# A change to a kernel

A Trainium2 kernel in Tile. Each change is traced through the code before it is run; then its result is given, and at the end why.

## The inputs

From the reference program:

~~~python
kernel_name = 'mk_sandwich_d1_jaxref_r4_d6f964'
~~~

The reference program's inputs, by name, type and shape:

~~~text
L0_attn_x: float32 [4, 1024, 256]
L0_attn_ln1_g: float32 [256]
L0_attn_ln1_b: float32 [256]
L0_attn_wq: float32 [256, 256]
L0_attn_wk: float32 [256, 256]
L0_attn_wv: float32 [256, 256]
L0_attn_wo: float32 [256, 256]
L0_attn_bo: float32 [256]
L0_attn_ln2_g: float32 [256]
L0_attn_ln2_b: float32 [256]
L0_attn_w_ff1: float32 [256, 1024]
L0_attn_b_ff1: float32 [1024]
L0_attn_w_ff2: float32 [1024, 256]
L0_attn_b_ff2: float32 [256]
L0_attn_w_d: float32 [256, 256]
L0_attn_b_d: float32 [256]
L0_ffn_norm_w: float32 [256]
L0_ffn_w1: float32 [1024, 256]
L0_ffn_w3: float32 [1024, 256]
L0_ffn_w2: float32 [256, 1024]
L0_ffn_gate_w: float32 [8, 256]
L0_ffn_a1: float32 [8, 16, 256]
L0_ffn_b1: float32 [8, 1024, 16]
L0_ffn_a3: float32 [8, 16, 256]
L0_ffn_b3: float32 [8, 1024, 16]
L0_ffn_a2: float32 [8, 16, 1024]
L0_ffn_b2: float32 [8, 256, 16]
~~~

## The kernel

This version passes the check below. Parts that the changes do not touch are left out, as marked.

~~~python
from contextlib import ExitStack
import concourse.bass as bass
import concourse.tile as tile
from concourse import mybir
from concourse.masks import make_identity, make_upper_triangular
from concourse._compat import with_exitstack
F32 = mybir.dt.float32
U32 = mybir.dt.uint32
I32 = mybir.dt.int32
AF = mybir.ActivationFunctionType
ALU = mybir.AluOpType
AX = mybir.AxisListType
P = 128
D = 256
DC = D // P
HEADS, DH = 4, 64
FF = 1024
FC = FF // P
E, R = 8, 16
SCALING = 2.0
QK_SCALE = DH ** -0.25
NB, NTOK = 4, 1024
TB = 4
HT = TB // 2
BLK = TB * P
BPB = NTOK // BLK
NBLK = NB * BPB
HALF = P // 2
QUOTA = (4 * BLK, BLK, BLK)
REST = sum(QUOTA)
ROWS = REST + NBLK * BLK - min(QUOTA) + P
RW = 262
R_LO, R_HI, R_W, R_ID, R_SC, R_SH = range(D, D + 6)
ORDER = (
# ... lines 35 to 38 left out
V_LN1G, V_LN1B, V_LN2G, V_LN2B, V_BFF2, V_NORM, V_BFF1 = 0, 2, 4, 6, 8, 10, 12
# ... lines 40 to 63 left out
):
    nc = tc.nc
    PSUM = bass.MemoryType.PSUM
    wp = ctx.enter_context(tc.tile_pool(name="wp", bufs=1))
    sm = ctx.enter_context(tc.tile_pool(name="sm", bufs=2))
    xp = ctx.enter_context(tc.tile_pool(name="xp", bufs=3))
    sp = ctx.enter_context(tc.tile_pool(name="sp", bufs=2))
    bp = ctx.enter_context(tc.tile_pool(name="bp", bufs=1))
    x1p = ctx.enter_context(tc.tile_pool(name="x1p", bufs=2))
    gp = ctx.enter_context(tc.tile_pool(name="gp", bufs=4))
    qp = ctx.enter_context(tc.tile_pool(name="qp", bufs=2))
    mp1 = ctx.enter_context(tc.tile_pool(name="mp1", bufs=1))
    mp2 = ctx.enter_context(tc.tile_pool(name="mp2", bufs=2))
    ps = ctx.enter_context(tc.tile_pool(name="ps", bufs=2, space=PSUM))
    phh = ctx.enter_context(tc.tile_pool(name="phh", bufs=2, space=PSUM))
    pyy = ctx.enter_context(tc.tile_pool(name="pyy", bufs=1, space=PSUM))
    dr = ctx.enter_context(tc.tile_pool(name="dr", bufs=1, space=bass.MemoryType.DRAM))
    rows = dr.tile([ROWS, RW], F32, tag="rows", name="rows")
    kept = dr.tile([NBLK * BLK, RW], F32, tag="kept", name="kept")
    ident = wp.tile([P, P], F32, tag="ident", name="ident")
    make_identity(nc, ident)
    ones = wp.tile([P, P], F32, tag="ones", name="ones")
    nc.gpsimd.memset(ones, 1.0)
    neghalf = wp.tile([P, 2 * TB], F32, tag="neghalf", name="neghalf")
    nc.gpsimd.memset(neghalf, -0.5)
    eidx = wp.tile([P, E, R], F32, tag="eidx", name="eidx")
# ... lines 90 to 92 left out
    eidx_b = eidx_f.unsqueeze(1).to_broadcast([P, TB, P])
    eidx_h = eidx_f.rearrange("p (h r) -> p h r", h=2)
    before = wp.tile([P, P], F32, tag="before", name="before")
    make_upper_triangular(nc, before, 1.0, diag=False)
    quota = wp.tile([P, 3, HT], F32, tag="quota", name="quota")
    second = wp.tile([P, 3, HT], F32, tag="second", name="second")
    origin = wp.tile([P, 3, HT], F32, tag="origin", name="origin")
# ... lines 100 to 103 left out
    full = wp.tile([P, 2 * BPB, 3], F32, tag="full", name="full")
    wants = sorted({(after, n) for _, _, after, n in ORDER if any(n)})
    for k, (_, n) in enumerate(wants):
        for c in range(3):
            nc.gpsimd.memset(full[:, k, c : c + 1], float(n[c]))
    count = wp.tile([P, 3], F32, tag="count", name="count")
    short = wp.tile([P, 3], F32, tag="short", name="short")
    nc.gpsimd.memset(count, 0.0)
    nc.gpsimd.memset(short, 0.0)
    number = wp.tile([P, TB], F32, tag="number", name="number")
    nc.gpsimd.iota(number, pattern=[[1, TB]], base=0, channel_multiplier=TB,
                   allow_small_or_imprecise_dtypes=True)
    flank = wp.tile([P, 2], F32, tag="flank", name="flank")
    nc.gpsimd.memset(flank[0:HALF, 0:1], -1.0)
    nc.gpsimd.memset(flank[0:HALF, 1:2], 1.0)
    nc.gpsimd.memset(flank[HALF:P, 0:1], 1.0)
    nc.gpsimd.memset(flank[HALF:P, 1:2], 0.0)
    cbds = []
    for c in range(DC):
        t = wp.tile([P, P], F32, tag=f"cbd{c}", name=f"cbd{c}")
        nc.gpsimd.memset(t, 0.0)
        cbds.append(t)
    xts = {}
    def tokens(ap, i):
        return ap[i * BLK : (i + 1) * BLK, :].rearrange("(p t) d -> p t d", t=TB)
    def load_x(i):
        xt = xp.tile([P, TB, RW], F32, tag="x", name=f"x_{i}")
        nc.sync.dma_start(out=xt[:, :, 0:D], in_=tokens(x, i))
        xts[i] = xt
    def load_w(eng, src, shape, name, pattern=None, **kw):
        t = wp.tile(shape, F32, tag=name, name=name)
        eng.dma_start(out=t, in_=src.rearrange(pattern, **kw) if pattern else src)
        return t
# ... lines 137 to 143 left out
    wff2_s = mp1.tile([P, FC, D], F32, tag="actA", name="wff2_s")
# ... lines 145 to 153 left out
    b3_s = load_w(nc.sync, b3, [P, FF], "b3_s")
    a2_s = load_w(nc.sync, a2, [P, FC, P], "a2_s", "(c p) f -> p c f", p=P)
    w2_s = load_w(nc.sync, w2, [P, FC, D], "w2_s", "(c p) f -> p c f", p=P)
    b2_s = load_w(nc.sync, b2, [P, D], "b2_s")
    none = mp1.tile([P, BLK], F32, tag="kz", name="none")
    nc.gpsimd.memset(none, float(NBLK * BLK))
    nc.sync.dma_start(
        out=rows[0 : NBLK * BLK, :].rearrange("(p n) d -> p n d", p=P),
        in_=none[:, 0:RW].unsqueeze(1).to_broadcast([P, NBLK * TB, RW]),
    )
    free = {"V": 0.0, "A": 0.0, "G": 0.0}
    pe, idle = [0.0], [0.0]
    homes = [(ps, "ps"), (ps, "ps"), (phh, "ph"), (phh, "ph"), (pyy, "py")]
    slots, last = [0.0] * len(homes), [0]
    def now():
        return pe[0] / 2400.0 + idle[0]
    def plan(engine, cost, after):
        free[engine] = max(free[engine], now(), after) + cost
        return free[engine] + 0.1
    def V(cost, after=0.0):
        return plan("V", cost, after)
    def A(cost, after=0.0):
        return plan("A", cost, after)
    def G(cost, after=0.0):
        return plan("G", cost, after)
    def calm():
        return free["V"] - 0.5
    def psum(name):
        last[0] = slots.index(min(slots))
        slots[last[0]] = 1e9
        pool, tag = homes[last[0]]
        if tag == "ps":
            return ps.tile([P, BLK], F32, tag=tag, name=name)
        return pool.tile([P, 2, BLK], F32, tag=tag, name=name)[:, 0, :]
    def read_out(end, slot=None):
        slots[last[0] if slot is None else slot] = end
        return end
    def blk(shape, tag, name):
        return bp.tile(shape, F32, tag=tag, name=name)
    def small(shape, tag, name, bufs=None):
        return sm.tile(shape, F32, tag=tag, name=name, **({"bufs": bufs} if bufs else {}))
    def mm(out_, lhsT, rhs, start, stop, **kw):
        pe[0] += 4 * max(rhs.shape[-1], 64) * min(lhsT.shape[0], lhsT.shape[-1], P) // P
        nc.tensor.matmul(out_, lhsT=lhsT, rhs=rhs, start=start, stop=stop, **kw)
    def flip(out_, in_):
        pe[0] += 2 * P
        nc.tensor.transpose(out_, in_, ident)
    def vcol(v, c):
        return vec[:, v + c : v + c + 1]
    def tiles(name, n=TB):
        return (small([P, n, 6], "st", f"st_{name}", 8),
                small([P, n, 2], f"mv{name[:2]}", f"mv_{name}", 6))
    def stats(t, st, mv, js, after=0.0, o=0):
        for j in js:
            nc.vector.bn_stats(out=st[:, j - o, :], in_=t[:, j, 0:D])
            nc.vector.bn_aggr(out=mv[:, j - o, :], in_=st[:, j - o, :])
            end = V(0.57, after)
        return end
    def rsqrt(mv, eps, name, after=0.0):
        n = mv.shape[1]
        a = small([P, n], "rsa", f"rsa_{name}", 8)
        r = small([P, n], "rs", f"rs_{name}", 8)
        nc.vector.tensor_scalar(a, mv[:, :, 1], eps, None, ALU.add)
        nc.gpsimd.tensor_tensor(r, a, neghalf[:, 0:n], ALU.pow)
        return a, r, G(1.1, V(0.15, after))
    def rsqrt2(mv, eps, eps2, name, tag, after=0.0):
        n = mv.shape[1]
        a = small([P, 2, n], "r2a", f"r2a_{name}", 6)
        q = small([P, n], "r2q", f"r2q_{name}", 6)
        r = small([P, 2, n], tag, f"r2_{name}", 6)
        nc.vector.tensor_scalar(a[:, 0, :], mv[:, :, 1], eps, None, ALU.add)
        nc.vector.reciprocal(q, a[:, 0, :])
        nc.vector.tensor_tensor(q, q, mv[:, :, 1], ALU.mult)
        nc.vector.tensor_scalar(a[:, 1, :], q, eps2, None, ALU.add)
        nc.gpsimd.tensor_tensor(
            r.rearrange("p a t -> p (a t)"), a.rearrange("p a t -> p (a t)"),
            neghalf[:, 0 : 2 * n], ALU.pow,
        )
        return r, G(1.1 if n < TB else 1.65, V(0.6, after))
    def less_mean(mv, r, name):
        m = small([P, mv.shape[1]], "lm", f"lm_{name}", 8)
        nc.vector.scalar_tensor_tensor(m, mv[:, :, 0], -1.0, r, ALU.mult, ALU.mult)
        return m, V(0.15)
    def normalize(dst, src, mv, r, lm, lm_end, who, o=0):
        ends = []
        for k, w in enumerate(who):
            j = o + k
            if w == "V":
# ... lines 242 to 253 left out
    def transposed(src, name, evacuate):
        for c in range(DC):
            pt = psum(f"pt_{name}_{c}")
            for j in range(TB):
                flip(pt[:, j * P : (j + 1) * P], src[:, j, c * P : (c + 1) * P])
            evacuate(c, pt)
            end = read_out(A(0.7, now() + 0.2))
            yield end if c == DC - 1 else 0.0
    wff2d_s = wp.tile([P, FC, D], F32, tag="wff2d", name="wff2d")
    bff1_s = wp.tile([P, FC], F32, tag="bff1", name="bff1")
    cs_s = wp.tile([P, D], F32, tag="cs", name="cs")
# ... lines 265 to 285 left out
    def prepare_ff():
# ... lines 287 to 289 left out
        wff2T = mp1.tile([P, DC, FF], F32, tag="actB", name="wff2T")
# ... lines 291 to 335 left out
    def front(i):
        b, h = divmod(i, BPB)
        def new(what, shape):
            pool, tag = {
                "z": (x1p, "x1"), "hT": (bp, "h2T"), "q": (mp1, "copy"), "k0": (gp, "g"),
                "k1": (gp, "g"),
            }[what] if i == 1 else (bp, what)
            return pool.tile(shape, F32, tag=tag, name=f"{what}_{i}")
# ... lines 344 to 359 left out
        hT = new("hT", [P, DC, BLK])
        def to_h(c, pt):
            nc.scalar.activation(
                hT[:, c, :], pt, AF.Identity, bias=vcol(V_LN1B, c), scale=vcol(V_LN1G, c)
            )
        yield from transposed(z, f"h{i}", to_h)
        q = new("q", [P, TB, D])
        for jj in range(0, TB, 2):
# ... lines 368 to 434 left out
        qT = qp.tile([P, DC, BLK], F32, tag="qT", name=f"qT_{i}")
        qTs[i] = qT
        def to_q(c, pt):
            nc.scalar.copy(qT[:, c, :], pt)
        for _ in transposed(q, f"q{i}", to_q):
            yield 0.0
        kt = new("q", [P, TB, D])
        for jj in range(0, TB, 2):
# ... lines 443 to 456 left out
        if h == 0:
            kz = mp1.tile([P, DC, D], F32, tag="kz", name=f"kz_{b}")
# ... lines 459 to 471 left out
        zk = mix = mp1.tile([P, DC, D], F32, tag="mix", name=f"mix_{b}")
        pt = psum(f"pzk_{b}")
# ... lines 474 to 502 left out
    def middle(i):
        xt, qT, mix = xts[i], qTs[i], mixes[i // BPB]
        mv, r = norms[i]
        x1 = x1p.tile([P, TB, D], F32, tag="x1", name=f"x1_{i}")
# ... lines 507 to 509 left out
        for jj in range(0, TB, 2):
# ... lines 511 to 531 left out
        h2T = blk([P, DC, BLK], "h2T", f"h2T_{i}")
        def to_h2(c, pt):
            nc.scalar.copy(h2T[:, c, :], pt)
        yield from transposed(x1, f"h2_{i}", to_h2)
        yield lambda: i > 0 or once.done
        y = x1
        W = BLK // 2
        for hf in range(2):
            ts = slice(hf * W, (hf + 1) * W)
            gs = []
            for fp in range(FC // 2):
                pf = psum(f"pf_{i}_{hf}_{fp}")
                g = gp.tile([P, BLK], F32, tag="g", name=f"g_{i}_{hf}_{fp}")
# ... lines 545 to 590 left out
    def tail(i, hf, y, mv, e):
# ... lines 592 to 594 left out
        _, r, e = rsqrt(mv, 1e-5, f"y_{u}", e)
# ... lines 596 to 610 left out
        W = BLK // 2
        gT = mp1.tile([P, DC, W], F32, tag="gT", name=f"gT_{u}")
        pt = psum(f"pt_t{u}")
# ... lines 614 to 631 left out
        at = sm.tile([P, HT, 8], U32, tag="at", name=f"at_{u}")
# ... lines 633 to 638 left out
        nc.scalar.activation(th, th, AF.Tanh, scale=0.5)
# ... lines 640 to 645 left out
        kind = small([P, 3, HT], "kind", f"kind_{u}")
# ... lines 647 to 671 left out
        V(0.4)
        row = small([P, 3, HT], "row", f"row_{u}")
        nc.vector.tensor_tensor(row, rank, second, ALU.is_ge)
        nc.vector.scalar_tensor_tensor(row, row, 256.0, rank, ALU.mult, ALU.add)
        nc.vector.tensor_tensor(row, row, origin, ALU.add)
        over = small([P, 3, HT], "over", f"over_{u}")
        past = small([P, 3, HT], "past", f"past_{u}")
        nc.vector.tensor_tensor(over, rank, quota, ALU.is_ge)
        nc.vector.tensor_tensor(past, rank, quota, ALU.subtract)
        nc.vector.tensor_scalar(past, past, 0.0, None, ALU.max)
        rest = small([P, HT], "rest", f"rest_{u}")
        nc.vector.tensor_reduce(rest, past.rearrange("p c t -> p t c"), AX.X, ALU.add)
        nc.vector.tensor_scalar(rest, rest, float(REST), None, ALU.add)
        nc.vector.tensor_tensor(past, rest.unsqueeze(1).to_broadcast([P, 3, HT]), row, ALU.subtract)
        nc.vector.tensor_tensor(past, past, over, ALU.mult)
        nc.vector.tensor_tensor(row, row, past, ALU.add)
        nc.vector.tensor_tensor(row, row, kind, ALU.mult)
        nc.vector.tensor_reduce(rest, row.rearrange("p c t -> p t c"), AX.X, ALU.add)
        to = sm.tile([P, HT], I32, tag="to", name=f"to_{u}")
        nc.vector.tensor_copy(to, rest)
        e = V(1.6)
        for j in range(HT):
            scatter(rows, to[:, j : j + 1], xt[:, o + j, :], ROWS - 1, "rows")
        nc.sync.dma_start(out=tokens(kept, i)[:, ts, :], in_=xt[:, ts, :])
        stored[i] = stored.get(i, 0) + 1
        if stored[i] == 2:
            routed[i] = G(2.2, e) + 3.0
            for k, (after, _) in enumerate(wants):
                if after == i:
                    lack = small([P, 3], "lack", f"lack_{i}")
                    nc.vector.tensor_tensor(lack, count, full[:, k, :], ALU.is_lt)
                    nc.vector.tensor_tensor(short, short, lack, ALU.max)
                    V(0.15)
        else:
            G(2.2, e)
    def normed(dst, row, end, js=range(TB)):
        ends = []
        for j in js:
            sc, sh = row[:, j, R_SC : R_SC + 1], row[:, j, R_SH : R_SH + 1]
            if j % 2 == 0:
                nc.vector.tensor_scalar(dst[:, j, :], row[:, j, 0:D], sc, sh, ALU.mult, ALU.add)
                ends.append(V(0.41, end))
            else:
                nc.scalar.activation(dst[:, j, :], row[:, j, 0:D], AF.Identity, bias=sh, scale=sc)
                ends.append(A(0.6, end))
        return max(ends)
    def scatter(dst, at, src, last_row, group):
        ins = nc.gpsimd.indirect_dma_start(
            out=dst[:, :], out_offset=bass.IndirectOffsetOnAxis(ap=at, axis=0), in_=src,
            in_offset=None, bounds_check=last_row, oob_is_err=False,
        ).ins
        if group in groups:
            tc.declare_no_dep(ins, group=group, reason="no two of these rows are the same")
        groups.add(group)
        tc.add_to_no_dep_group(group, ins)
    groups = set()
    moe, taken, ended = {}, set(), set()
    def prepare(n, kind, src):
        row = sp.tile([P, TB, RW], F32, tag="row", name=f"row_{n}")
        nc.sync.dma_start(out=row, in_=src)
        yield now() + 3.0
        u0 = mp2.tile([P, 2, BLK], F32, tag="u0", name=f"u0_{n}")
        t = u0.rearrange("p a n -> p (a n)").rearrange("p (t d) -> p t d", d=D)
        e = normed(t, row, 0.0)
        to = sm.tile([P, TB], I32, tag="back", name=f"back_{n}")
        nc.vector.tensor_scalar(to, row[:, :, R_ID], 0.0, float(NBLK * BLK), ALU.max, ALU.min)
        V(0.15)
        yield e
        tT = mp2.tile([P, DC, BLK], F32, tag="tT", name=f"tT_{n}")
        def to_t(c, pt):
            nc.scalar.activation(tT[:, c, :], pt, AF.Copy, scale=vcol(V_NORM, c))
        yield from transposed(t, f"s{n}", to_t)
        yield calm()
        m0 = mp2.tile([P, BLK], F32, tag="m0", name=f"m0_{n}")
        m1 = mp2.tile([P, BLK], F32, tag="m1", name=f"m1_{n}")
        wt = mp2.tile([P, BLK], F32, tag="wt", name=f"wt_{n}")
        sel = m1.rearrange("p (t r) -> p t r", r=P)
        if kind == "LU":
            for j in range(TB):
                nc.vector.tensor_tensor(
                    sel[:, j, :].rearrange("p (h r) -> p h r", h=2), eidx_h,
                    row[:, j, R_LO : R_HI + 1].unsqueeze(2).to_broadcast([P, 2, HALF]),
                    ALU.is_equal,
                )
                e = V(0.24)
        elif kind == "H":
            for k in range(2):
                for j in range(2):
                    nc.vector.tensor_tensor(
                        sel[:, 2 * k + j, :].rearrange("p (h r) -> p h r", h=2), eidx_h,
                        row[:, j : TB : 2, R_LO + k : R_LO + k + 1].to_broadcast([P, 2, HALF]),
                        ALU.is_equal,
                    )
                    e = V(0.24)
        else:
            nc.vector.tensor_tensor(
                sel, eidx_b, row[:, :, R_LO : R_LO + 1].to_broadcast([P, TB, P]), ALU.is_equal
            )
            e = V(0.69)
        yield e
        pm = psum(f"pm_{n}")
        for j in range(TB):
            flip(pm[:, j * P : (j + 1) * P], sel[:, j, :])
        nc.scalar.activation(m0, pm, AF.Copy, scale=SCALING)
        e = read_out(A(0.6, now() + 0.2))
        yield 0.0
        if kind == "G":
            nc.vector.tensor_tensor(
                sel, eidx_b, row[:, :, R_HI : R_HI + 1].to_broadcast([P, TB, P]), ALU.is_equal
            )
            yield V(0.69)
            pm = psum(f"pm1_{n}")
            for j in range(TB):
                flip(pm[:, j * P : (j + 1) * P], sel[:, j, :])
            nc.scalar.activation(m1, pm, AF.Copy, scale=SCALING)
            e = read_out(A(0.6, now() + 0.2))
            yield 0.0
        def weights():
            pm = psum(f"pmw_{n}")
            for j in range(TB):
                flip(pm[:, j * P : (j + 1) * P], row[:, j, R_W : R_W + 1].to_broadcast([P, P]))
            nc.scalar.copy(wt, pm)
            if kind == "LU":
                nc.scalar.activation(m1, pm, AF.Identity, bias=flank[:, 1:2], scale=flank[:, 0:1])
                A(0.6, now() + 0.2)
            elif kind == "H":
                nc.scalar.copy(m1[0:HALF, 0 : BLK // 2], pm[0:HALF, 0 : BLK // 2])
                nc.scalar.copy(m1[HALF:P, 0 : BLK // 2], pm[HALF:P, BLK // 2 : BLK])
                A(0.8, now() + 0.2)
            return read_out(A(0.6, now() + 0.2))
        us = [u0]
        if kind == "LU":
            w = weights()
            yield max(e, calm())
            nc.gpsimd.tensor_tensor(m1, m1, m0, ALU.mult)
            G(1.3, w)
            for a in range(2):
                pu = psum(f"pu_{n}_{a}")
                for c in range(DC):
                    mm(pu, a13_s[:, c, a * P : (a + 1) * P], tT[:, c, :], c == 0, c == DC - 1)
                nc.vector.tensor_tensor(u0[:, a, :], pu, m0, ALU.mult)
                e = read_out(V(0.69, now() + 0.2))
                yield 0.0
        elif kind == "H":
            yield max(e, calm())
            dm = wt
            nc.vector.tensor_tensor(
                dm[:, 0 : BLK // 2], m0[:, BLK // 2 : BLK], m0[:, 0 : BLK // 2], ALU.subtract
            )
            V(0.4)
            pu = psum(f"pu_{n}")
            for a in range(2):
                for c in range(DC):
                    for h in range(2):
                        r = slice(h * HALF, (h + 1) * HALF)
                        mm(pu[r, a * 256 : (a + 1) * 256],
                           a13_s[:, c, a * P + h * HALF : a * P + (h + 1) * HALF],
                           tT[:, c, h * 256 : (h + 1) * 256], a == 0 and c == 0,
                           a == 1 and c == DC - 1, skip_group_check=True)
            for k, m in enumerate((m0, dm)):
                nc.vector.tensor_tensor(
                    u0[:, k, :].rearrange("p (a n) -> p a n", a=2),
                    pu.rearrange("p (a n) -> p a n", a=2),
                    m[:, 0 : BLK // 2].unsqueeze(1).to_broadcast([P, 2, BLK // 2]), ALU.mult,
                )
                e = V(0.69, now() + 0.2)
            read_out(e)
        else:
            yield max(e, calm())
            dm = wt
            nc.vector.tensor_tensor(dm, m1, m0, ALU.subtract)
            V(0.69)
            us.append(mp1.tile([P, 2, BLK], F32, tag="copy", name=f"u1_{n}"))
            for a in range(2):
                pu = psum(f"pu_{n}_{a}")
                for c in range(DC):
                    mm(pu, a13_s[:, c, a * P : (a + 1) * P], tT[:, c, :], c == 0, c == DC - 1)
                nc.vector.tensor_tensor(us[a][:, 0, :], pu, m0, ALU.mult)
                nc.vector.tensor_tensor(us[a][:, 1, :], pu, dm, ALU.mult)
                e = read_out(V(1.38, now() + 0.2))
                yield 0.0
        if kind != "LU":
            weights()
        moe[n] = (row, to, tT, m0, m1, wt, us, e)
    W13 = ((w1_s, b1_s), (w3_s, b3_s))
    def experts(n, kind):
        row, to, tT, m0, m1, wt, us, ready = moe[n]
        halves = [mp1.tile([P, FC // 2, BLK], F32, tag=t, name=f"{t}_{n}") for t in ("actA", "actB")]
        low, high = slice(0, HALF), slice(HALF, P)
        HB = BLK // 2
        py = pyy.tile([P, 2, BLK], F32, tag="py", name=f"py_{n}")
        def new(tag, name):
            return mp2.tile([P, BLK], F32, tag=tag, name=f"{name}_{n}")
        def two(ap):
            return ap.rearrange("p (h n) -> p h n", h=2)
        def base(f):
            ph = phh.tile([P, 2, BLK], F32, tag="ph", name=f"ph_{n}_{f}")
            fs = slice(f * P, (f + 1) * P)
            for a, (w, _) in enumerate(W13):
                for c in range(DC):
                    if kind == "H":
                        for h in range(2):
                            mm(ph[:, h, a * HB : (a + 1) * HB], w[:, c, fs],
                               tT[:, c, h * HB : (h + 1) * HB], a == 0 and c == 0, False,
                               skip_group_check=True)
                    else:
                        mm(ph[:, a, :], w[:, c, fs], tT[:, c, :], c == 0,
                           kind == "LU" and c == DC - 1)
            return ph
        def swiglu(h1, h3, th, after):
            nc.scalar.activation(th, h1, AF.Tanh, scale=0.5)
            e = A(0.6, after)
            nc.vector.scalar_tensor_tensor(th, th, 1.0, h1, ALU.add, ALU.mult)
            nc.vector.tensor_tensor(th, th, h3, ALU.mult)
            return V(1.38, e)
        def inner(f, k, ph):
            fs = slice(f * P, (f + 1) * P)
            act = new(f"act{k}", f"act{k}_{f}")
            if kind == "G":
                for a, (_, bw) in enumerate(W13):
                    mm(ph[:, a, :], bw[:, fs], us[a][:, k, :], False, True,
                       **({"skip_group_check": True} if k else {}))
                return act, swiglu(ph[:, 0, :], ph[:, 1, :], act, now() + 0.2)
            for a, (_, bw) in enumerate(W13):
                for h, r in enumerate((low, high)):
                    mm(ph[:, h, a * HB : (a + 1) * HB], bw[r, fs],
                       us[0][r, k, a * HB : (a + 1) * HB], False, a == 1, skip_group_check=True)
            return act, swiglu(ph[:, :, 0:HB], ph[:, :, HB:BLK], two(act), now() + 0.2)
        def down(f, acts):
            if kind == "G":
                for k in range(2):
                    mm(py[:, k, :], a2_s[:, f, :], acts[k], f == 0, f == FC - 1)
                return
            for k in range(2):
                for h, r in enumerate((low, high)):
                    mm(py[r, 0, k * HB : (k + 1) * HB], a2_s[:, f, r],
                       acts[k][:, h * HB : (h + 1) * HB], f == 0 and k == 0,
                       f == FC - 1 and k == 1, skip_group_check=True)
        def mixed(f, acts, e):
            ac = halves[f // 4][:, f % 4, :]
            nc.gpsimd.tensor_tensor(ac, acts[1], acts[0], ALU.subtract)
            nc.gpsimd.tensor_tensor(ac, ac, wt, ALU.mult)
            nc.gpsimd.tensor_tensor(ac, ac, acts[0], ALU.add)
            G(3.8, e)
        def halved(f, ph, bc):
            fs = slice(f * P, (f + 1) * P)
            for a, (_, bw) in enumerate(W13):
                mm(ph[:, a, :], bw[low, fs], us[0][low, a, :], False, True, skip_group_check=True)
                mm(py[:, a, :], bw[high, fs], us[0][high, a, :], True, True)
            at = now() + 0.2
            acts = [new(f"act{k}", f"act{k}_{f}") for k in range(2)]
            nc.scalar.activation(acts[0], ph[:, 0, :], AF.Tanh, scale=0.5)
            e0 = A(0.6, at)
            nc.vector.tensor_tensor(py, py, bc, ALU.add)
            e1 = V(1.22, at)
            nc.scalar.activation(acts[1], py[:, 0, :], AF.Tanh, scale=0.5)
            e1 = A(0.6, e1)
            for h, act, e in ((ph, acts[0], e0), (py, acts[1], e1)):
                nc.vector.scalar_tensor_tensor(act, act, 1.0, h[:, 0, :], ALU.add, ALU.mult)
                nc.vector.tensor_tensor(act, act, h[:, 1, :], ALU.mult)
                e = V(1.38, e)
            return acts, e
        def copied(f, ph):
            bc = mp1.tile([P, 2, BLK], F32, tag="copy", name=f"copy_{n}_{f}")
            for a in range(2):
                nc.scalar.copy(bc[:, a, :], ph[:, a, :])
                e = A(0.6, now() + 0.2 - 1.7 * (1 - a))
            return bc, e
        def down_lu(f, acts):
            pa = psum(f"pya_{n}_{f}")
            for k, r in enumerate((low, high)):
                mm(pa[r, :], a2_s[:, f, r], acts[k], True, True)
            if f == 0:
                nc.vector.tensor_copy(yacc, pa)
            else:
                nc.vector.tensor_tensor(yacc, yacc, pa, ALU.add)
            return read_out(V(0.69, now() + 0.2))
        ph = base(0)
        if kind == "LU":
            yacc = mp1.tile([P, BLK], F32, tag="yacc", name=f"yacc_{n}")
            bc, e = copied(0, ph)
            yield max(ready, e)
            for f in range(FC):
                acts, ea = halved(f, ph, bc)
                if f:
                    down_lu(f - 1, pend)
                mixed(f, acts, ea)
                pend = acts
                if f < FC - 1:
                    yield 0.0
                    ph = base(f + 1)
                    bc, e = copied(f + 1, ph)
                    yield max(e, ea)
            e = ea
        else:
            yield ready
            pend = None
            for f in range(FC):
                a0, e = inner(f, 0, ph)
                nxt = base(f + 1) if f < FC - 1 else None
                yield e
                a1, e = inner(f, 1, ph)
# ... lines 974 to 977 left out
                yield 0.0
        o = tT.rearrange("p c n -> p (c n)").rearrange("p (t d) -> p t d", d=D)
        po = phh.tile([P, 2, BLK], F32, tag="ph", name=f"po_{n}")
        def share(j):
            return po[:, j // 2, j % 2 * D : (j % 2 + 1) * D]
        def up(j, f):
            mm(share(j), halves[f // 4][:, f % 4, j * P : (j + 1) * P], w2_s[:, f, :],
               j % 2 == 0 and f == 0, False, skip_group_check=True)
        def finish(jj):
            for j in (jj, jj + 1):
                if kind == "H":
                    r = high if jj else low
                    mm(share(j), ym[r, (j - jj) * P : (j - jj + 1) * P], b2_s[r, :], False,
                       j % 2 == 1, skip_group_check=True)
                else:
                    mm(share(j), ym[:, j * P : (j + 1) * P], b2_s, False, j % 2 == 1,
                       skip_group_check=True)
            nc.scalar.activation(
                o[:, jj : jj + 2, :].rearrange("p t d -> p (t d)"), po[:, jj // 2, :], AF.Copy,
                scale=0.5,
            )
            A(0.6, now() + 0.2)
        def end(jj, m):
# ... lines 1001 to 1004 left out
            for j in range(m):
                nc.vector.bn_stats(out=st[:, j, :], in_=o[:, jj + j, :])
                nc.vector.bn_aggr(out=mv[:, j, :], in_=st[:, j, :])
                V(0.57, free["A"])
                if j == 1 and m == TB:
                    yield calm()
            nc.vector.tensor_scalar(a[:, 0:m], mv[:, 0:m, 1], 1e-5, None, ALU.add)
            nc.gpsimd.tensor_tensor(r[:, 0:m], a[:, 0:m], neghalf[:, 0:m], ALU.pow)
            yield G(1.0, V(0.15))
            lm = small([P, TB], "lm", f"lm_o_{n}_{jj}", 8)
# ... lines 1015 to 1018 left out
            for j in range(m):
                if m == TB or j % 2:
                    nc.scalar.activation(
                        o[:, jj + j, :], o[:, jj + j, :], AF.Identity, bias=lm[:, j : j + 1],
                        scale=r[:, j : j + 1],
                    )
                    ee = A(0.4, e)
                else:
                    nc.vector.tensor_scalar(
                        o[:, jj + j, :], o[:, jj + j, :], r[:, j : j + 1], lm[:, j : j + 1],
                        ALU.mult, ALU.add,
                    )
                    ee = V(0.41, e)
            yield ee
            if m == TB:
                nc.gpsimd.tensor_tensor(o, o, row[:, :, 0:D], ALU.add)
                G(2.4)
            else:
                nc.vector.tensor_tensor(
                    o[:, jj : jj + m, :], o[:, jj : jj + m, :], row[:, jj : jj + m, 0:D], ALU.add
                )
                V(0.65)
            for j in range(jj, jj + m):
                scatter(out, to[:, j : j + 1], o[:, j, :], NBLK * BLK - 1, "out")
                G(1.1)
            if jj + m == TB:
                ended.add(n)
            yield 0.0
        for j in range(2):
            for f in range(FC - 1):
                up(j, f)
            yield 0.0
        yield e
        ym = new("act0", "ym")
        if kind == "LU":
            e = down_lu(FC - 1, pend)
            nc.vector.tensor_tensor(ym, yacc, m1, ALU.mult)
            e = V(0.69)
        else:
            down(FC - 1, pend)
            y1 = new("act1", "ym1")
            if kind == "H":
                m, w, w0 = HB, m1[:, 0:HB], m0[:, 0:HB]
                w1_, p0, p1 = m0[:, HB:BLK], py[:, 0, 0:HB], py[:, 0, HB:BLK]
            else:
                m, w, w0, w1_, p0, p1 = BLK, wt, m0, m1, py[:, 0, :], py[:, 1, :]
            y0, y1 = ym[:, 0:m], y1[:, 0:m]
            nc.vector.tensor_tensor(y0, p0, w0, ALU.mult)
            nc.vector.tensor_tensor(y1, p1, w1_, ALU.mult)
            nc.vector.tensor_tensor(y1, y1, y0, ALU.subtract)
            nc.vector.tensor_tensor(y1, y1, w, ALU.mult)
            nc.vector.tensor_tensor(y0, y0, y1, ALU.add)
            e = V(3.5 * m / BLK, now() + 0.2)
        for j in range(2):
            up(j, FC - 1)
        for f in range(FC):
            up(2, f)
        yield e
        finish(0)
        final = n == len(ORDER) - 1
        if final:
            closing.append(Stream(always, lambda: end(0, 2)))
        for f in range(FC):
            up(3, f)
        finish(2)
        closing.append(Stream(always, lambda: end(2, 2) if final else end(0, TB)))
    closing = []
    class Stream:
        def __init__(self, may, *gs):
            self.steps = (h for g in gs for h in g())
            self.may = may
            self.ready, self.done = 0.0, False
        def can(self):
            if self.done or not self.may() or min(slots) > now() + 0.2:
                return False
            self.may = always
            return self.ready <= now()
        def step(self):
            h = next(self.steps, None)
            if h is None:
                self.done = True
            elif callable(h):
                self.may = h
            else:
                self.ready = h
    def always():
        return True
    EN = mybir.EngineType
    with tc.manual_schedule(engines={EN.PE, EN.DVE, EN.Activation, EN.Pool}):
        fronts = [
            Stream(lambda i=i: i < 3 or stored.get(i - 3) == 2,
                   *([prepare_attn] if i == 0 else []), lambda i=i: front(i))
            for i in range(NBLK)
        ]
        once = Stream(always, prepare_ff)
        blocks = [
            Stream(lambda i=i: i // BPB in mixes and (i < 2 or 2 * i - 3 in turned),
                   lambda i=i: middle(i))
            for i in range(NBLK)
        ]
        ready = [
            Stream(lambda n=n, after=after: after in routed and now() >= routed[after]
                   and (n == 0 or n - 1 in moe) and (n < 2 or n - 2 in ended),
                   lambda n=n, kind=kind, at=at: prepare(
                       n, kind,
                       rows[at : at + BLK, :].rearrange("(t p) d -> p t d", p=P)))
            for n, (kind, at, after, _) in enumerate(ORDER)
        ]
        def sides():
            yield from closing
            yield from ready
            yield from tails
            for i in range(NBLK):
                yield blocks[i]
                yield fronts[i]
            yield once
        def side():
            return next((s for s in sides() if s.can()), None)
        def wait(main=None):
            at = [s.ready for s in [*sides(), *([main] if main else [])] if not s.done]
            at += [min(slots) - 0.2, *routed.values()]
            idle[0] += max(min((t for t in at if t > now()), default=now()) - now(), 0.05)
        for n, (kind, _, after, _) in enumerate(ORDER):
            while not ready[n].done:
                s = side()
                if s:
                    s.step()
                else:
                    wait()
            del homes[2:], slots[2:]
            main = Stream(always, lambda: experts(n, kind))
            while not main.done:
                s = side()
                if s:
                    s.step()
                elif main.ready <= now():
                    main.step()
                else:
                    wait(main)
        for s in closing:
            while not s.done:
                s.step()
    flag = sm.tile([P, 1], F32, tag="flag", name="flag")
    nc.vector.tensor_reduce(flag, short, AX.X, ALU.max)
    flag_i = sm.tile([P, 1], I32, tag="flag_i", name="flag_i")
    nc.vector.tensor_copy(flag_i, flag)
    lacking = nc.values_load(flag_i[0:1, 0:1], min_val=0, max_val=1)
    with tc.If(lacking > 0):
        with tc.For_i(0, NBLK, 1) as i:
            groups.clear()
            closing.clear()
            for _ in prepare("all", "G", kept[bass.ds(i * BLK, BLK), :].rearrange(
                    "(t p) d -> p t d", p=P)):
                pass
            for _ in experts("all", "G"):
                pass
            for s in closing:
                while not s.done:
                    s.step()
_VECS = ["attn_ln1_g", "attn_ln1_b", "attn_ln2_g", "attn_ln2_b", "attn_b_ff2", "ffn_norm_w", "attn_b_ff1"]
def kernel(**inputs):
    import numpy as _np
    import concourse.bacc as _bacc
    import concourse.tile as _tile
    from concourse import mybir as _mybir
    from concourse.bass_utils import run_bass_kernel_spmd as _run
    g = {n[3:]: _np.asarray(v) for n, v in inputs.items()}
    shape = g["attn_x"].shape
    laid = {
        "x": g["attn_x"].reshape(NB * NTOK, D),
        "vecs": _np.concatenate([g[n].reshape(-1, P).T for n in _VECS], axis=1),
        "wqv": _np.concatenate([g["attn_wq"], g["attn_wv"]], axis=1),
        "wk": g["attn_wk"],
        "wo": g["attn_wo"],
        "bo": g["attn_bo"],
        "wff1": g["attn_w_ff1"],
        "wff2": g["attn_w_ff2"],
        "wd": g["attn_w_d"],
        "bd": g["attn_b_d"],
        "a13": _np.concatenate([g["ffn_a1"].reshape(E * R, D), g["ffn_a3"].reshape(E * R, D)], axis=0).T,
        "gate": g["ffn_gate_w"].T,
        "w1": g["ffn_w1"].T,
        "w3": g["ffn_w3"].T,
        "b1": g["ffn_b1"].transpose(0, 2, 1).reshape(E * R, FF),
        "b3": g["ffn_b3"].transpose(0, 2, 1).reshape(E * R, FF),
        "a2": g["ffn_a2"].reshape(E * R, FF).T,
        "w2": g["ffn_w2"].T,
        "b2": g["ffn_b2"].transpose(0, 2, 1).reshape(E * R, D),
    }
    nc = _bacc.Bacc("TRN2", target_bir_lowering=False, num_devices=1)
    arrays, args = {}, []
    for name, a in laid.items():
        a = _np.ascontiguousarray(a)
        arrays[f"in_{name}_dram"] = a
        args.append(nc.dram_tensor(f"in_{name}_dram", a.shape, _mybir.dt.from_np(a.dtype), kind="ExternalInput").ap())
    args.append(nc.dram_tensor("out_0_dram", (NB * NTOK, D), F32, kind="ExternalOutput").ap())
    with _tile.TileContext(nc) as tc:
        sandwich_kernel(tc, *args)
    r = _run(nc, [arrays], core_ids=[0])
    return r.results[0]["out_0_dram"].reshape(shape)
~~~

## The check

Each version is built for the chip and then run in the instruction-level simulator with its race detector on. The run must end, and the outputs must be finite and agree with the reference within bounds. A version can fail by a data race, a semaphore race, a deadlock, NaN or inf, wrong values, a read of memory that it has not written, or a refusal by the build. The simulator fills memory that was never written with NaN and refuses most reads of bytes that still belong to an earlier tile. Tile gives a tile its slot at its first write; tiles of one tag take their slots in the order in which the code first writes them, while other ready work may be reordered; a deadlock over slots is found when the kernel is built.

## Change 1, to the kernel above

~~~diff
--- before.py
+++ after.py
@@ -176,6 +176,18 @@
         return plan("A", cost, after)
     def G(cost, after=0.0):
         return plan("G", cost, after)
+    later = []
+    def defer(key, after, cost, do):
+        later.append((key, after, cost, do))
+    def catch_up(key=None, soon=None):
+        while later:
+            if soon is not None and max(free["G"], later[0][1]) > soon:
+                break
+            if key is not None and key not in [k for k, *_ in later]:
+                break
+            _, after, cost, do = later.pop(0)
+            do()
+            G(cost, after)
     def calm():
         return free["V"] - 0.5
     def psum(name):
@@ -730,18 +742,6 @@
         row = sp.tile([P, TB, RW], F32, tag="row", name=f"row_{n}")
         nc.sync.dma_start(out=row, in_=src)
         yield now() + 3.0
-        u0 = mp2.tile([P, 2, BLK], F32, tag="u0", name=f"u0_{n}")
-        t = u0.rearrange("p a n -> p (a n)").rearrange("p (t d) -> p t d", d=D)
-        e = normed(t, row, 0.0)
-        to = sm.tile([P, TB], I32, tag="back", name=f"back_{n}")
-        nc.vector.tensor_scalar(to, row[:, :, R_ID], 0.0, float(NBLK * BLK), ALU.max, ALU.min)
-        V(0.15)
-        yield e
-        tT = mp2.tile([P, DC, BLK], F32, tag="tT", name=f"tT_{n}")
-        def to_t(c, pt):
-            nc.scalar.activation(tT[:, c, :], pt, AF.Copy, scale=vcol(V_NORM, c))
-        yield from transposed(t, f"s{n}", to_t)
-        yield calm()
         m0 = mp2.tile([P, BLK], F32, tag="m0", name=f"m0_{n}")
         m1 = mp2.tile([P, BLK], F32, tag="m1", name=f"m1_{n}")
         wt = mp2.tile([P, BLK], F32, tag="wt", name=f"wt_{n}")
@@ -768,6 +768,12 @@
                 sel, eidx_b, row[:, :, R_LO : R_LO + 1].to_broadcast([P, TB, P]), ALU.is_equal
             )
             e = V(0.69)
+        u0 = mp2.tile([P, 2, BLK], F32, tag="u0", name=f"u0_{n}")
+        t = u0.rearrange("p a n -> p (a n)").rearrange("p (t d) -> p t d", d=D)
+        te = normed(t, row, 0.0)
+        to = sm.tile([P, TB], I32, tag="back", name=f"back_{n}")
+        nc.vector.tensor_scalar(to, row[:, :, R_ID], 0.0, float(NBLK * BLK), ALU.max, ALU.min)
+        V(0.15)
         yield e
         pm = psum(f"pm_{n}")
         for j in range(TB):
@@ -775,17 +781,6 @@
         nc.scalar.activation(m0, pm, AF.Copy, scale=SCALING)
         e = read_out(A(0.6, now() + 0.2))
         yield 0.0
-        if kind == "G":
-            nc.vector.tensor_tensor(
-                sel, eidx_b, row[:, :, R_HI : R_HI + 1].to_broadcast([P, TB, P]), ALU.is_equal
-            )
-            yield V(0.69)
-            pm = psum(f"pm1_{n}")
-            for j in range(TB):
-                flip(pm[:, j * P : (j + 1) * P], sel[:, j, :])
-            nc.scalar.activation(m1, pm, AF.Copy, scale=SCALING)
-            e = read_out(A(0.6, now() + 0.2))
-            yield 0.0
         def weights():
             pm = psum(f"pmw_{n}")
             for j in range(TB):
@@ -799,12 +794,28 @@
                 nc.scalar.copy(m1[HALF:P, 0 : BLK // 2], pm[HALF:P, BLK // 2 : BLK])
                 A(0.8, now() + 0.2)
             return read_out(A(0.6, now() + 0.2))
+        if kind == "LU":
+            w = weights()
+            defer(("m1", n), w, 1.3, lambda: nc.gpsimd.tensor_tensor(m1, m1, m0, ALU.mult))
+            yield 0.0
+        if kind == "G":
+            nc.vector.tensor_tensor(
+                sel, eidx_b, row[:, :, R_HI : R_HI + 1].to_broadcast([P, TB, P]), ALU.is_equal
+            )
+            yield V(0.69)
+            pm = psum(f"pm1_{n}")
+            for j in range(TB):
+                flip(pm[:, j * P : (j + 1) * P], sel[:, j, :])
+            nc.scalar.activation(m1, pm, AF.Copy, scale=SCALING)
+            e = read_out(A(0.6, now() + 0.2))
+            yield 0.0
+        yield te
+        tT = mp2.tile([P, DC, BLK], F32, tag="tT", name=f"tT_{n}")
+        def to_t(c, pt):
+            nc.scalar.activation(tT[:, c, :], pt, AF.Copy, scale=vcol(V_NORM, c))
+        yield from transposed(t, f"s{n}", to_t)
         us = [u0]
         if kind == "LU":
-            w = weights()
-            yield max(e, calm())
-            nc.gpsimd.tensor_tensor(m1, m1, m0, ALU.mult)
-            G(1.3, w)
             for a in range(2):
                 pu = psum(f"pu_{n}_{a}")
                 for c in range(DC):
@@ -813,7 +824,6 @@
                 e = read_out(V(0.69, now() + 0.2))
                 yield 0.0
         elif kind == "H":
-            yield max(e, calm())
             dm = wt
             nc.vector.tensor_tensor(
                 dm[:, 0 : BLK // 2], m0[:, BLK // 2 : BLK], m0[:, 0 : BLK // 2], ALU.subtract
@@ -837,7 +847,6 @@
                 e = V(0.69, now() + 0.2)
             read_out(e)
         else:
-            yield max(e, calm())
             dm = wt
             nc.vector.tensor_tensor(dm, m1, m0, ALU.subtract)
             V(0.69)
@@ -886,6 +895,7 @@
             return V(1.38, e)
         def inner(f, k, ph):
             fs = slice(f * P, (f + 1) * P)
+            catch_up((n, f - 2, 2))
             act = new(f"act{k}", f"act{k}_{f}")
             if kind == "G":
                 for a, (_, bw) in enumerate(W13):
@@ -909,16 +919,18 @@
                        f == FC - 1 and k == 1, skip_group_check=True)
         def mixed(f, acts, e):
             ac = halves[f // 4][:, f % 4, :]
-            nc.gpsimd.tensor_tensor(ac, acts[1], acts[0], ALU.subtract)
-            nc.gpsimd.tensor_tensor(ac, ac, wt, ALU.mult)
-            nc.gpsimd.tensor_tensor(ac, ac, acts[0], ALU.add)
-            G(3.8, e)
+            for k, (x0, x1, op) in enumerate((
+                (acts[1], acts[0], ALU.subtract), (ac, wt, ALU.mult), (ac, acts[0], ALU.add)
+            )):
+                defer((n, f, k), e, 1.28,
+                      lambda x0=x0, x1=x1, op=op: nc.gpsimd.tensor_tensor(ac, x0, x1, op))
         def halved(f, ph, bc):
             fs = slice(f * P, (f + 1) * P)
             for a, (_, bw) in enumerate(W13):
                 mm(ph[:, a, :], bw[low, fs], us[0][low, a, :], False, True, skip_group_check=True)
                 mm(py[:, a, :], bw[high, fs], us[0][high, a, :], True, True)
             at = now() + 0.2
+            catch_up((n, f - 2, 2))
             acts = [new(f"act{k}", f"act{k}_{f}") for k in range(2)]
             nc.scalar.activation(acts[0], ph[:, 0, :], AF.Tanh, scale=0.5)
             e0 = A(0.6, at)
@@ -1030,20 +1042,22 @@
                     )
                     ee = V(0.41, e)
             yield ee
-            if m == TB:
-                nc.gpsimd.tensor_tensor(o, o, row[:, :, 0:D], ALU.add)
-                G(2.4)
-            else:
+            if m < TB:
                 nc.vector.tensor_tensor(
                     o[:, jj : jj + m, :], o[:, jj : jj + m, :], row[:, jj : jj + m, 0:D], ALU.add
                 )
-                V(0.65)
+                ee = V(0.65)
+            def store(j):
+                if m == TB:
+                    nc.gpsimd.tensor_tensor(o[:, j, :], o[:, j, :], row[:, j, 0:D], ALU.add)
+                scatter(out, to[:, j : j + 1], o[:, j, :], NBLK * BLK - 1, "out")
+                if j == TB - 1:
+                    ended.add(n)
             for j in range(jj, jj + m):
-                scatter(out, to[:, j : j + 1], o[:, j, :], NBLK * BLK - 1, "out")
-                G(1.1)
-            if jj + m == TB:
-                ended.add(n)
+                defer(("out", n, j), ee, 1.75 if m == TB else 1.1, lambda j=j: store(j))
             yield 0.0
+        catch_up((n, FC - 2, 2))
+        yield free["G"] - 1.2
         for j in range(2):
             for f in range(FC - 1):
                 up(j, f)
@@ -1069,11 +1083,12 @@
             nc.vector.tensor_tensor(y1, y1, w, ALU.mult)
             nc.vector.tensor_tensor(y0, y0, y1, ALU.add)
             e = V(3.5 * m / BLK, now() + 0.2)
-        for j in range(2):
+        for f in range(FC - 1):
+            up(2, f)
+        catch_up((n, FC - 1, 2))
+        yield max(e, free["G"])
+        for j in range(3):
             up(j, FC - 1)
-        for f in range(FC):
-            up(2, f)
-        yield e
         finish(0)
         final = n == len(ORDER) - 1
         if final:
@@ -1133,10 +1148,12 @@
                 yield fronts[i]
             yield once
         def side():
+            catch_up(soon=now() + 0.2)
             return next((s for s in sides() if s.can()), None)
         def wait(main=None):
             at = [s.ready for s in [*sides(), *([main] if main else [])] if not s.done]
             at += [min(slots) - 0.2, *routed.values()]
+            at += [max(free["G"], later[0][1])] if later else []
             idle[0] += max(min((t for t in at if t > now()), default=now()) - now(), 0.05)
         for n, (kind, _, after, _) in enumerate(ORDER):
             while not ready[n].done:
@@ -1158,6 +1175,7 @@
         for s in closing:
             while not s.done:
                 s.step()
+        catch_up()
     flag = sm.tile([P, 1], F32, tag="flag", name="flag")
     nc.vector.tensor_reduce(flag, short, AX.X, ALU.max)
     flag_i = sm.tile([P, 1], I32, tag="flag_i", name="flag_i")
@@ -1175,6 +1193,7 @@
             for s in closing:
                 while not s.done:
                     s.step()
+            catch_up()
 _VECS = ["attn_ln1_g", "attn_ln1_b", "attn_ln2_g", "attn_ln2_b", "attn_b_ff2", "ffn_norm_w", "attn_b_ff1"]
 def kernel(**inputs):
     import numpy as _np
~~~

### Trace

1. Hunks in diff order.
 - `later`, `defer`, `catch_up`: a Python FIFO of Pool instructions emitted later.
 - `prepare`: `m0/m1/wt` selection moves ahead of `u0`, `to` (tag "back") and `tT`. The LU `weights()` moves up. The G second selection sits after it. The LU multiply into `m1` is deferred.
 - `inner`, `halved`: `catch_up((n, f - 2, 2))` before new `act0/act1` tiles (mp2, two slots).
 - `mixed`: three Pool ops into `halves` (tags actA, actB, one slot) are deferred.
 - `end`: per-row add and scatter deferred in `store`; `ended.add(n)` moves there.
 - `experts`: `catch_up((n, FC - 2, 2))` before the `up` loops; `catch_up((n, FC - 1, 2))` before the f = 7 products.
 - `side`, `wait`: timed flush and its wake time. `catch_up()` at the end of the schedule and inside `For_i`.

2. `catch_up` by hand. With `key=(n,4,2)` and `later = [("m1",n+1), (n,4,0), (n,4,1), (n,4,2), (n,5,0)]`, each trip tests that the key is still listed, pops the head, and runs it. After four pops the key is gone, the loop breaks, and (n,5,0) remains. With an absent key, as at f = 0 (n,-2,2), it breaks at once. An absent key also means everything queued before it was popped, because only the head is ever removed. With neither argument it empties the list.

3. Lambda bindings. `mixed` binds `x0`, `x1`, `op` as defaults, and `ac` belongs to that call. `store` receives `j=j`, while `m, o, row, to, n` do not change in that generator. The LU lambda captures `m1, m0` of its own `prepare`, not rebound. `ee` is passed by value. No late binding picks a wrong tile.

4. Does a deferred blend outlive its `act` slots? act0_0 and act0_1 take slots 0 and 1; act0_2 takes slot 0. Before act0_2, `inner(2,0)` flushes through (n,0,2), so both reads of `acts[0]` and the `acts[1]` read are already emitted. At f = 4 key (n,2,2) does the same, and at f = 7 key (n,5,2). In `halved` the call stands ahead of `acts = [new(...)...]`. The PE reader `down_lu(f - 1, pend)` is emitted one trip earlier. For H and G the corresponding call is in the left-out lines 974 to 977, which the diff does not alter.

5. The end of the act rotation: after act0_6 (slot 0) and act0_7 (slot 1), `ym` takes slot 0. (n,6,2) was forced by `catch_up((n, FC - 2, 2))`, so its readers are out. `ym1` on act1 likewise follows act1_6. Blend 7 may still be queued while `ym` exists, but it reads slot 1. The next experts call's act0_0 wants slot 1, and `catch_up((n, FC - 1, 2))` precedes this generator's finish. In LU the act1 rotation has no `ym1`, so the next act1_0 takes act1_6's slot, also free.

6. Could TensorE read `halves` before the blend is emitted? The first `up(j, f)` loop runs f = 0..6 for j = 0, 1, after the flush of (n,6,2). `up(2, f)` for f = 0..6 needs the same. `up(j, FC - 1)` for j = 0, 1, 2 follows the flush of (n,7,2); `up(3, f)` comes later still. So each RAW edge is seen in program order. The first write of actA is now a deferred op, but the previous user's last read, `up(3, f)`, was emitted in the previous experts call.

7. PSUM flags after the reordering. `share(0)` and `share(1)` are bank 0 of `po`: start only at j = 0, f = 0. j = 1 finds its columns' bits clear and overwrites first, the behaviour the Trainium skill's PSUM page gives for a single clear of a bank. Bank 1 starts at `up(2, 0)`, then f = 1..6, then f = 7, then j = 3 with no start. No second start hits an open group. `finish(0)` follows the f = 7 products of j = 0 and 1; its b2 products add in the same bank.

8. LU `m1`. Sequence: `sel` (a view of m1) written by Vector; flipped into `pm`; `m0` copied out; `weights()` writes `wt` and overwrites `m1`; the deferred op multiplies by `m0`. The consumer is `tensor_tensor(ym, yacc, m1, ALU.mult)`. ("m1", n) is queued before any (n, f, k), since `ready[n].done` precedes `experts(n)`. The forced flush of (n,6,2) therefore covers it. Nothing rewrites `m0` in between for LU.

9. `u0` is both `t` and the product tile. `normed` writes it, `transposed(t, ...)` reads all four chunks in both trips, and only afterwards `u0[:, a, :]` is written. For G, R_HI selection overwrites `sel` after the first flips, then `m1` takes the copied result, then `dm = wt` is computed from both. For H, `dm` is read into `u0` before `weights()` overwrites `wt`. `m0` is written before `dm` in every kind.

10. Do slots for n+2 arrive while n has deferred users? row, to, tT, m0, m1, wt and u0 all rotate over two. `ready[n + 2]` needs `n in ended`, now set inside `store(TB - 1)`, after the last scatter of n is emitted. The FIFO puts blends of n ahead of it. So the gate got later, not weaker. For the final n, `end(0,2)` and `end(2,2)` queue j = 0, 1 and 2, 3; only j = 3 marks it.

11. Could the Python loop hang on that later gate? While `ready[n]` waits, `side()` flushes heads with time at most now + 0.2. `wait()` adds the head's time and always advances at least 0.05. Time reaches the head, the store runs, the gate opens. No cycle is visible.

12. Engine legality. Deferred Pool ops use `m1`, `m0`, `ac`, acts, `wt`, `o`, `row`, all SBUF. `store` adds [128, 256] slices, written before its scatter of that slice. In the main schedule the "out" group still holds only output scatters of distinct rows; dummy ids clamp to 4096 and drop at bounds 4095. No tile, shape or tag is new, so space is unchanged.

13. The `copy` tag (one slot) is used by `u1_n` in G preparation and by LU's `bc`. A G preparation running beside LU or G experts would collide. Preparation is timed and ORDER is left out, so the pairing cannot be resolved; the diff adds no user, only moves the transposes before `u1_n`. This is residual risk. `psum`/`read_out` pairs have no yield between them, so `last[0]` stays right.

14. Fallback loop: the blends of `experts("all")` use keys ("all", f, k), flushed by the same calls. `catch_up()` inside `For_i` emits the stores in the body, and the list was emptied before the loop, so no main-schedule op leaks in.

15. Weighing: the riskiest new access is the deferred blend reading act tiles under rotation of two, closed by `catch_up((n, f - 2, 2))`; the output store is closed by `ended.add(n)` inside `store`. What remains is timing-dependent interleaving through hidden ORDER. The forecast is a pass.

Verdict before the run: it passes the check (chance of passing: 82 in 100).

### Result

The version passed the check.

## Why change 1 passed

A near version read memory that it had not written, or went out of bounds:

~~~text
RuntimeError: Attempt to read data for sbuf tensor actB_0_1798 (id: 303) accessed memory that's potentially conflicting with
  - wff2T_232 (line 302, id: 51)
~~~

From that version to this one:

~~~diff
--- before.py
+++ after.py
@@ -1057,4 +1057,6 @@
                 defer(("out", n, j), ee, 1.75 if m == TB else 1.1, lambda j=j: store(j))
             yield 0.0
+        catch_up((n, FC - 2, 2))
+        yield free["G"] - 1.2
         for j in range(2):
             for f in range(FC - 1):
@@ -1062,5 +1064,4 @@
             yield 0.0
         yield e
-        catch_up((n, FC - 2, 2))
         ym = new("act0", "ym")
         if kind == "LU":
~~~

`mixed` no longer issues the three Pool operations that write `halves`; it only queues them. TensorE reads the same bytes in `up`, through `halves[f // 4][:, f % 4, :]`. Tile can order the read after the write only if the write was issued first in the code, so a forced flush must stand before each read.

On the `f = 7` trip, `catch_up((n, f - 2, 2))` forces the queue only through blend 5. The first `up` loop then reads `f = 0..6`, and blend 6 writes `[:, 2, :]` of the actB tile. In this version `catch_up((n, FC - 2, 2))` stands ahead of that loop. The later `catch_up((n, FC - 1, 2))` stands ahead of the `f = 7` products.

The near version made the same call after the loop and just before `ym`. Whether blend 6 was out in time then depended on the timed flush in `side`. Its message names the reader's tile, `actB_0`, and the earlier owner of the tag, `wff2T`: the bytes read had not been replaced by this tile's write. That the chunk was blend 6's is likely, since the message gives no index. The deciding rule comes from the code's issue order and the message. The new `yield free["G"] - 1.2` affects only pacing.

On a chip. No chip run of this version is shown, and a pass in the simulator leaves that open.

The trace in hindsight. The forecast was right. Step 6 decided it: it places the first `up` loop after the flush of (n,6,2), the very line the near version had too late.

Step 6 is false for n = 0 where it says "the previous user's last read, `up(3, f)`, was emitted in the previous experts call". There the earlier tiles are `wff2_s` for actA and `wff2T` for actB.

Step 9, "in every kind", is false: LU forms no `dm`.

Step 13, "only moves the transposes before `u1_n`", is false: they already stood before it and now come later in `prepare`. It also omits `front(1)`, which uses tag "copy".

Step 4 (H and G calls) and step 13 (ORDER, and the claim on `psum`/`read_out` pairs) rested partly on left-out lines. The pass settles these doubts for the simulated schedule.

To carry over. When a change turns the writes of a tile into queued callbacks, find for each reader, on every engine, the forced flush that issues that write before the read. A flush placed for slot reuse or driven by estimated time does not cover a reader that comes earlier in the code.
